# A change to a kernel

A Trainium2 kernel in raw Bass. Each change is traced through the code before it is run; then its result is given, and at the end why.

## The inputs

From the reference program:

~~~python
kernel_name = 'mk_cond_resid_d2_seqx_r8_1a7272'
~~~

The reference program's inputs, by name, type and shape:

~~~text
x: float32 [32, 32, 256]
cond_2048: float32 [32, 256]
L1_cond_ada_w: float32 [256, 1536]
L1_cond_ada_b: float32 [1536]
L1_cond_qkv_w: float32 [256, 6144]
L1_cond_qkv_b: float32 [6144]
L1_cond_out_w: float32 [2048, 256]
L1_cond_out_b: float32 [256]
L1_cond_ffn_w1: float32 [256, 1024]
L1_cond_ffn_b1: float32 [1024]
L1_cond_ffn_w2: float32 [1024, 256]
L1_cond_ffn_b2: float32 [256]
~~~

## The kernel

This version passes the check below. Parts that the changes do not touch are left out, as marked.

~~~python
from contextlib import ExitStack
import concourse.bass as bass
from concourse import mybir
F32 = mybir.dt.float32
F32R = mybir.dt.float32r
ALU = mybir.AluOpType
ACT = mybir.ActivationFunctionType
AX_X = mybir.AxisListType.X
P = 128
HALVES = 2
EPS = 1e-6
def cond_resid_block_kernel(nc, x, cond, ada_w, ada_b, qkv_w, qkv_b, out_w, out_b,
                            ffn_w1, ffn_b1, ffn_w2, ffn_b2, out):
    B, T, C = x.shape
    TOK = B * T
    CT = C // P
    INNER = out_w.shape[0]
    NH = INNER // P
    GH = 4
    NG = NH // GH
    HT = TOK // HALVES
    HB = B // HALVES
    TG = HT // P
    QB = P // T
    MLP = ffn_w1.shape[1]
    MT = MLP // P
    ADA = ada_w.shape[1] // P
    SCALE = float(P) ** -0.5
    PIECE = 512
    UNIT_BANKS = 2 * GH + TG
    assert T == 32 and HT == PIECE and GH * P == PIECE and CT == 2 and MT == 8
    B_QKV, B_ADA = 0, 3 * NH
    B_OUT = B_ADA + ADA
    B_F1 = B_OUT + CT
    B_F2 = B_F1 + MT
# ... lines 36 to 48 stand in the diff
            return ctx.enter_context(nc.sbuf_tensor(name, shape, dt))
        def sem(name):
            return ctx.enter_context(nc.semaphore(name))
        x0 = sb("x0", [P, CT, TOK])
        xc = sb("xc", [P, CT, TOK])
        x1h = sb("x1h", [P, CT, TOK], F32R)
        x1l = sb("x1l", [P, CT, TOK], F32R)
        yacc = sb("yacc", [P, CT, TOK])
        raw = sb("raw", [P, 8 * PIECE])
# ... lines 58 to 70 stand in the diff
        bT = sb("bT", [P, NBIAS])
        condT = sb("condT", [P, CT, B])
        adaT = sb("adaT", [P, ADA, B])
        bg = sb("bg", [P, 3, GH])
        mx = sb("mx", [P, GH * TG])
        sm = sb("sm", [P, GH * TG])
        rc = sb("rc", [P, GH * TG])
        ve = sb("ve", [P, TG])
# ... lines 79 to 99 stand in the diff
        s_const, s_id0, s_zero = sem("constants_set"), sem("ident_zeroed"), sem("pt_zeroed")
# ... lines 101 to 110 stand in the diff
        s_vt = sem("ln_var_transposed")
        s_sc, s_mod, s_x1f = sem("ln_scaled"), sem("ln_normed"), sem("x1_full")
        s_hi, s_lo = sem("x1_high"), sem("x1_low")
        s_whi, s_wlo = sem("weights_high"), sem("weights_low")
        s_proj, s_ev = sem("projections"), sem("projections_copied")
        s_s, s_mx, s_sd, s_e = sem("scores"), sem("score_max"), sem("scores_less_max"), sem("exps")
        s_sum, s_rc, s_pn, s_pt = sem("exp_sums"), sem("sum_recips"), sem("probs"), sem("probs_transposed")
        s_pv, s_ohi, s_olo = sem("attn_out"), sem("attn_out_high"), sem("attn_out_low")
        s_y, s_ya = sem("out_proj"), sem("out_proj_added")
        s_res, s_xs, s_gt = sem("residual_gated"), sem("residuals_summed"), sem("ffn_gated")
        s_f1, s_hf, s_hhi = sem("ffn_hidden"), sem("gelu_done"), sem("hidden_high")
        s_hlo = (sem("hidden_low_even"), sem("hidden_low_odd"))
        s_f2, s_fin, s_ft = sem("ffn_out"), sem("result_ready"), sem("result_transposed")
        s_fe = (sem("result_copied_v"), sem("result_copied_a"))
        s_out = sem("stored")
        def part(t, ct, span):
            return t[:, ct, span[0]:span[0] + span[1]]
        def half(t, ct, n):
            return part(t, ct, (n * HT, HT))
        def by_batch(ap):
            return ap.rearrange("p (b t) -> p b t", t=T)
        def ada(chunk, ct, span):
            b0, nb = span[0] // T, span[1] // T
            return adaT[:, CT * chunk + ct, b0:b0 + nb].unsqueeze(2).to_broadcast([P, nb, T])
        def ln_in(n, ct):
            return part(xc if n < NC else yacc, ct, NORMS[n])
        def ln_c(n, ct):
            return part(yacc if n < NC else x0, ct, NORMS[n])
        def ln_sq(n, ct):
# ... lines 140 to 163 stand in the diff
            def load_group(hg):
                for i in range(3):
                    if not isinstance(hg, int):
                        sp.wait_ge(s_wlo, hg * 8 - 8 + 2 * i + 2)
                    sp.dma_start(raw[:, 1024 * i:1024 * (i + 1)].rearrange("p (k n) -> p k n", k=CT),
                                 qkv_v[:, :, bass.ds(hg * PIECE + i * INNER, PIECE)]).then_inc(s_raw[i], 16)
                if not isinstance(hg, int):
                    sp.wait_ge(s_wlo, hg * 8)
# ... lines 172 to 184 stand in the diff
                load_group(hg)
            w1_v = ffn_w1.rearrange("(k p) n -> p k n", p=P)
            w2_v = ffn_w2.rearrange("(k p) n -> p k n", p=P)
            for i in range(4):
                sp.wait_ge(s_wlo, 8 * (NG - 1) + 2 * i + 2)
                dst = raw[:, 1024 * i:1024 * (i + 1)]
                if i < 2:
                    sp.dma_start(dst, w1_v[:, i, :]).then_inc(s_raw[i], 16)
# ... lines 193 to 195 left out
            for n in range(2 * HALVES):
                sp.wait_ge(s_fe[n % 2], n // 2 + 1)
                sp.dma_start(out_v[:, 2 * n:2 * n + 2, :],
                             otok[:, 0, n, :].rearrange("p (m c) -> p m c", c=C)).then_inc(s_out, 16)
            sp.wait_ge(s_out, 16 * 2 * HALVES)
        @block.gpsimd
        def _(g):
            g.memset(ident[:, :], 0.0).then_inc(s_id0, 1)
            g.wait_ge(s_id0, 1)
            g.affine_select(out=ident[:, :], in_=ident[:, :], compare_op=ALU.not_equal, fill=1.0,
# ... lines 206 to 217 stand in the diff
                    g.wait_ge(s_whi, hg * 8 + (p + 1))
                    g.tensor_tensor(wl[:, cols], raw[:, cols], wh[:, cols].bitcast(F32), ALU.subtract)\
                        .then_inc(s_wlo, 1)
            def rstd(n):
                nt = NORMS[n][1] // P
                g.wait_ge(s_ve, n + 1)
                g.tensor_tensor(rs[:, 0:nt], ve[:, 0:nt], mhalf[:, 0:nt], ALU.pow).then_inc(s_rs, 1)
# ... lines 225 to 232 stand in the diff
            with g.Fori(1, NG - 1) as hg:
                low_parts(hg, range(6, 8))
                low_parts(hg + 1, range(0, 6))
            low_parts(NG - 1, range(6, 8))
            low_parts(NG, range(0, 4))
            rstd(3)
# ... lines 239 to 245 left out
            rstd(4)
            hidden_low(0, 6)
            for m in (0, 2, 4, 6):
                hidden_low(1, m)
# ... lines 250 to 255 stand in the diff
                    cols = slice(PIECE * p, PIECE * (p + 1))
                    if p % 2 == 0:
                        a.wait_ge(s_raw[p // 2], hg * 16 + 16)
                        if not first:
                            if p < 6:
                                a.wait_ge(s_proj, hg * 24 - 8 + 4 * (p // 2))
                            else:
                                a.wait_ge(s_y, hg * 4)
# ... lines 264 to 282 stand in the diff
                        a.wait_ge(s_ev, hg * 24)
                    else:
                        a.wait_ge(s_ohi, hg * 8)
                    a.sem_inc(s_bgfree, 1)
                if isinstance(hg, int) and hg == 0:
                    a.wait_ge(s_btc, 1)
                src = bT[:, B_QKV:B_QKV + 3 * NH].rearrange("p (w g h) -> p w g h", w=3, g=NG)
                a.activation(bg[:, first:first + count, :], src[:, first:first + count, bass.ds(hg, 1), :]
                             .rearrange("p w g h -> p w (g h)"), ACT.Copy).then_inc(s_bg, 1)
            def squares(n):
                for ct in range(CT):
                    a.wait_ge(s_xm, CT * n + ct + 1)
                    a.activation(ln_sq(n, ct), ln_c(n, ct), ACT.Square).then_inc(s_sq, 1)
            def x1_high(n):
                for ct in range(CT):
# ... lines 298 to 311 stand in the diff
                if j < 2 * GH:
                    dst = (q_sb if j < GH else k_sb)[:, j % GH, :]
                    a.activation(dst, src, ACT.Identity, bias=bg[:, j // GH, j % GH:j % GH + 1])\
                        .then_inc(s_ev, 1)
                else:
                    a.activation(v_sb[:, u, j - 2 * GH, :], src, ACT.Copy).then_inc(s_ev, 1)
            def evac_chunk(j):
                chunk, i = divmod(j, 6)
                t0, nt = CHUNKS[chunk]
                a.wait_ge(s_proj, j + 1)
                if i < 4:
# ... lines 323 to 327 left out
                    m.then_inc(s_ev, 1)
                else:
                    a.activation(v_sb[:, 0, t0 // P + i - 4, :], PB[j % 3][:, :], ACT.Copy).then_inc(s_ev, 1)
            def exps(hg, u):
                a.wait_ge(s_sd, hg * 2 + (u + 1))
                a.activation(pe_[:, :], sd[:, :], ACT.Exp, scale=SCALE).then_inc(s_e, 1)
            def o_high(hg, prev, heads):
                for h in heads:
                    a.wait_ge(s_pv, hg * 8 + (4 * prev + h + 1))
                    a.activation(oh[:, h, :], OB[h % 2][:, :], ACT.Identity,
                                 bias=bg[:, 2, h:h + 1]).then_inc(s_ohi, 1)
# ... lines 339 to 351 left out
            def group(hg, last=False):
# ... lines 353 to 370 left out
                o_high(hg, 0, (0, 1))
                evac(hg, 1, 4)
                o_high(hg, 0, (2, 3))
                second_half(hg, last)
            a.wait_ge(s_bg, 1)
            for j in range(UNIT_BANKS):
# ... lines 377 to 392 stand in the diff
            group(NG - 1, last=True)
            o_high(NG, -1, range(GH))
            x1_high(3)
            high_parts(NG, range(6, 8))
            def hidden(n, m):
# ... lines 398 to 400 left out
                a.activation(hf[:, m % 4, :], PB[m % 3][:, :], ACT.Gelu,
                             bias=bT[:, B_F1 + m:B_F1 + m + 1]).then_inc(s_hf, 1)
                a.wait_ge(s_hf, MT * n + m + 1)
                a.activation(hh[:, m, :], hf[:, m % 4, :], ACT.Copy).then_inc(s_hhi, 1)
# ... lines 405 to 408 left out
            x1_high(4)
            for m in range(MT):
                hidden(1, m)
            for n in range(HALVES):
                a.wait_ge(s_ft, 2 * n + 2)
# ... lines 414 to 450 stand in the diff
            def scale_up(n):
                for ct in range(CT):
                    v.wait_ge(s_sq, CT * n + ct + 1)
                    c = by_batch(ln_c(n, ct))
                    v.tensor_tensor(c, c, ada(SCALE1 if n < NC else SCALE2, ct, NORMS[n]), ALU.mult)\
                        .then_inc(s_sc, 1)
            def var_eps(n):
                v.wait_ge(s_var, n + 1)
                if n < 2:
                    nt = NORMS[n][1] // P
                    v.tensor_scalar(ve[:, 0:nt], STAT_BANK[n][:, 0:nt], EPS, None, ALU.add).then_inc(s_ve, 1)
                else:
                    v.transpose(vt[:, :, :], STAT_BANK[n][:, 0:P].rearrange("p (k r) -> p k r", r=T))\
                        .then_inc(s_vt, 1)
                    v.wait_ge(s_vt, n - 1)
                    v.tensor_scalar(ve[:, :], vt[:, :, 0:1].rearrange("p k r -> p (k r)"), EPS, None, ALU.add)\
                        .then_inc(s_ve, 1)
            def norm(n):
                v.wait_ge(s_rb, n + 1)
                v.wait_ge(s_sc, CT * (n + 1))
                for ct in range(CT):
                    v.tensor_tensor(ln_c(n, ct), ln_c(n, ct), RSTD_BANK[n][:, 0:NORMS[n][1]], ALU.mult)\
                        .then_inc(s_mod, 1)
            def shift(n):
                for ct in range(CT):
                    v.wait_ge(s_mod, CT * n + ct + 1)
                    c = by_batch(ln_c(n, ct))
                    v.tensor_tensor(c, c, ada(SHIFT1 if n < NC else SHIFT2, ct, NORMS[n]), ALU.add)\
                        .then_inc(s_x1f, 1)
            def x1_low(n):
                for ct in range(CT):
                    v.wait_ge(s_hi, CT * n + ct + 1)
                    v.tensor_tensor(part(x1l, ct, NORMS[n]), ln_c(n, ct),
                                    part(x1h, ct, NORMS[n]).bitcast(F32), ALU.subtract).then_inc(s_lo, 1)
            def modulation(i):
                (m0, m1), n = ADA_PARTS[i], ADA_PARTS[i][1] - ADA_PARTS[i][0]
                v.wait_ge(s_adap, i + 1)
                v.tensor_tensor(adaT[:, m0:m1, :], ADA_BANKS[i][:, 0:n * B].rearrange("p (m b) -> p m b", b=B),
                                bT[:, B_ADA + m0:B_ADA + m1].unsqueeze(2).to_broadcast([P, n, B]),
                                ALU.add).then_inc(s_adat, 1)
            def one_plus(i, scale):
                v.wait_ge(s_adat, ADA_STEPS[i])
                sc = adaT[:, CT * scale:CT * (scale + 1), :]
                v.tensor_scalar(sc, sc, 1.0, None, ALU.add).then_inc(s_adat, 1)
                v.wait_ge(s_adat, ADA_STEPS[i] + 1)
            def softmax_front(hg, u):
                scores = S_BANK[:, :].rearrange("p (n k) -> p n k", k=T)
                v.wait_ge(s_s, hg * 2 + (u + 1))
                v.tensor_reduce(mx[:, :], scores, AX_X, ALU.max).then_inc(s_mx, 1)
                v.wait_ge(s_mx, hg * 2 + (u + 1))
                v.tensor_tensor(sd[:, :].rearrange("p (n k) -> p n k", k=T), scores,
                                mx[:, :].unsqueeze(2).to_broadcast([P, GH * TG, T]), ALU.subtract)\
                    .then_inc(s_sd, 1)
            def softmax_probs(hg, u):
                e3 = pe_[:, :].rearrange("p (n k) -> p n k", k=T)
                v.wait_ge(s_e, hg * 2 + (u + 1))
                v.tensor_reduce(sm[:, :], e3, AX_X, ALU.add).then_inc(s_sum, 1)
# ... lines 508 to 513 left out
            def softmax_transpose(hg, u, heads=slice(0, GH)):
                v.wait_ge(s_pn, hg * 2 + (u + 1))
                cols = slice(heads.start * TG * T, heads.stop * TG * T)
                for b in range(QB):
                    rows_b = slice(T * b, T * (b + 1))
                    dst = pt[rows_b, u, heads, :, T * b:T * (b + 1)].rearrange("p h g q -> p (h g) q")
                    v.transpose(dst, pn[rows_b, cols].rearrange("p (n k) -> p n k", k=T)).then_inc(s_pt, 1)
            def softmax_back(hg, u):
                softmax_probs(hg, u)
                softmax_transpose(hg, u)
            def o_low(hg, prev, heads):
                group = hg if prev >= 0 else hg - 1
                for h in heads:
                    v.wait_ge(s_ohi, hg * 8 + (4 * prev + h + 1))
                    v.scalar_tensor_tensor(out=ol[:, h, :], in0=OB[h % 2][:, :],
                                           scalar=bT[:, bass.ds(group * GH + (2 * NH + h), 1)],
                                           in1=oh[:, h, :].bitcast(F32), op0=ALU.add, op1=ALU.subtract)\
                        .then_inc(s_olo, 1)
            def add_y(hg, prev, first=False):
                hn = prev % 2
                for ct in range(CT):
                    v.wait_ge(s_y, hg * 4 + (2 * prev + ct + 1))
                    if first:
                        v.tensor_copy(half(yacc, ct, hn), YB[ct][:, :]).then_inc(s_ya, 1)
                    else:
                        v.wait_ge(s_ya, hg * 4 + (2 * prev + ct - 3))
                        v.tensor_tensor(half(yacc, ct, hn), half(yacc, ct, hn), YB[ct][:, :], ALU.add)\
                            .then_inc(s_ya, 1)
            def unit(hg, u, first_y=False):
                o_low(hg, u - 1, range(GH))
# ... lines 544 to 600 stand in the diff
                unit(hg, 0)
                unit(hg, 1)
            unit(NG - 1, 0)
            def residual(n):
                span = NORMS[NC + n]
                for ct in range(CT):
                    v.wait_ge(s_ya, 2 * (2 * (NG - 1) + n) + ct + 1)
                    y = by_batch(half(yacc, ct, n))
                    v.scalar_tensor_tensor(out=y, in0=y, scalar=bT[:, B_OUT + ct:B_OUT + ct + 1],
                                           in1=ada(GATE1, ct, span), op0=ALU.add, op1=ALU.mult).then_inc(s_res, 1)
                for ct in range(CT):
                    v.wait_ge(s_res, CT * n + ct + 1)
                    v.tensor_tensor(half(yacc, ct, n), half(yacc, ct, n), half(xc, ct, n), ALU.add)\
# ... lines 614 to 620 stand in the diff
            add_y(NG - 1, 0)
            residual(0)
            softmax_front(NG - 1, 1)
            centre(3)
# ... lines 625 to 654 left out
            def gated(piece):
                n, ct, bank, toks = FFN2_PIECES[piece]
                span = (n * HT + toks.start, toks.stop - toks.start)
                dst = part(x0, ct, span)
# ... lines 659 to 665 left out
                v.tensor_tensor(dst, dst, part(xc, ct, span), ALU.add).then_inc(s_fin, 1)
            def store_copy(n):
                v.wait_ge(s_ft, 2 * n + 1)
                v.tensor_copy(otok[:, 0, 2 * n, :], S_BANK[:, :]).then_inc(s_fe[0], 1)
# ... lines 670 to 677 left out
            store_copy(1)
        @block.tensor
        def _(pe):
# ... lines 681 to 712 stand in the diff
                m.then_inc(s_mean, 1)
            def var(n):
                pe.wait_ge(s_sq, CT * (n + 1))
# ... lines 716 to 726 left out
            def spread(n):
                pe.wait_ge(s_rs, n + 1)
                for k in range(NORMS[n][1] // P):
                    if n < 2:
                        dst = RSTD_BANK[n][:, k * P:(k + 1) * P]
                    else:
                        dst = RSTD_BANK[n][:, :].rearrange("p (t k r) -> p k t r", t=TG, r=T)[:, k]
                    m = pe.matmul(dst, rs[:, k:k + 1].to_broadcast([P, P]), ident[:, :], start=True, stop=True)
                m.then_inc(s_rb, 1)
            def modulation(i):
                m0, m1 = ADA_PARTS[i]
                for c in range(m0, m1):
                    for kt in range(CT):
                        m = pe.matmul(ADA_BANKS[i][:, (c - m0) * B:(c - m0 + 1) * B],
# ... lines 741 to 768 stand in the diff
                pe.matmul(dst, wh[:, w_cols], a_lo, start=False, stop=False)
                return pe.matmul(dst, wh[:, w_cols], a_hi, start=False, stop=stop)
            def v_tile(dst, t0):
                tk = slice(t0, t0 + P)
# ... lines 773 to 778 left out
            def project(hg, u, js):
                toks = slice(u * HT, (u + 1) * HT)
                for j in js:
                    if j % GH == 0:
                        pe.wait_ge(s_wlo, hg * 8 + (2 * (j // GH) + 2))
                    pe.wait_ge(s_ev, hg * 24 + (12 * u + j - 2))
                    dst = PB[j % 3][:, :]
                    if j < 2 * GH:
                        for kt in range(CT):
                            c0 = 1024 * (j // GH) + PIECE * kt + P * (j % GH)
# ... lines 789 to 793 left out
            def project_chunk(chunk, banks_of):
                t0, nt = CHUNKS[chunk]
                toks = slice(t0, t0 + nt)
                for i in banks_of:
# ... lines 798 to 800 left out
                    if j >= 3:
                        pe.wait_ge(s_ev, j - 2)
                    if i < 4:
                        for h in range(2):
                            for kt in range(CT):
                                c0 = 1024 * (i // 2) + PIECE * kt + P * (2 * (i % 2) + h)
# ... lines 807 to 811 left out
            def scores(hg, u):
                pe.wait_ge(s_ev, hg * 24 + (12 * u + (2 * GH if not (isinstance(hg, int) and hg + u == 0) else 10)))
                if not (isinstance(hg, int) and hg + u == 0):
                    pe.wait_ge(s_sd, hg * 2 + u)
                for h in range(GH):
                    for t in range(TG):
                        for b in range(QB):
                            c = t * P + b * T
                            m = pe.matmul(S_BANK[b * T:(b + 1) * T, (h * TG + t) * T:(h * TG + t + 1) * T],
                                          q_sb[:, h, c:c + T], k_sb[:, h, c:c + T], start=True, stop=True)
                m.then_inc(s_s, 1)
            def attend(hg, prev, h, first=False):
                hn = prev % 2
                if h == 0:
                    pe.wait_ge(s_pt, hg * 8 + (4 * prev + 4))
                    pe.wait_ge(s_ev, hg * 24 + (12 * prev + 12))
# ... lines 828 to 833 left out
            def out_proj(hg, prev, h, first=False):
                pe.wait_ge(s_olo, hg * 8 + (4 * prev + h + 1))
                if h == 0:
                    pe.wait_ge(s_wlo, (hg if prev >= 0 else hg - 1) * 8 + 8)
                    if not first:
                        pe.wait_ge(s_ya, hg * 4 + 2 * prev)
                for ct in range(CT):
                    c0 = 3072 + C * h + P * ct
# ... lines 842 to 857 stand in the diff
                    mean(3)
                project(hg, u, (9, 10, 11))
                if last:
# ... lines 861 to 899 stand in the diff
            unit(NG - 1, 0)
            unit(NG - 1, 1, last=True)
            attend(NG, -1, 0)
            attend(NG, -1, 1)
            pe.wait_ge(s_sd, 2 * NG)
# ... lines 905 to 911 left out
            def ffn1(n, tiles):
                if 0 in tiles:
                    pe.wait_ge(s_lo, CT * (NC + n + 1))
                    pe.wait_ge(s_wlo, 8 * NG + 4)
                toks = slice(n * HT, (n + 1) * HT)
                for i in tiles:
                    if i >= 3 or n:
                        pe.wait_ge(s_hf, MT * n + max(i - 2, 0))
                    for kt in range(CT):
                        c0 = MLP * kt + P * i
# ... lines 922 to 924 left out
            def ffn2(piece, k):
                n, ct, bank, toks = FFN2_PIECES[piece]
                pe.wait_ge(s_hlo[k % 2], (MT * n + k) // 2 + 1)
                c0 = 2048 + C * k + P * ct
# ... lines 929 to 978 left out
    for i, (shape, dtype) in enumerate(_OUTS):
# ... lines 980 to 985 left out
~~~

## The check

Each version is built for the chip and then run in the instruction-level simulator with its race detector on. The run must end, and the outputs must be finite and agree with the reference within bounds. A version can fail by a data race, a semaphore race, a deadlock, NaN or inf, wrong values, a read of memory that it has not written, or a refusal by the build. The simulator fills memory that was never written with NaN and refuses most reads of bytes that still belong to an earlier tile.

## Change 1, to the kernel above

~~~diff
--- before.py
+++ after.py
@@ -36,13 +36,13 @@
     NBIAS = B_F2 + CT
     SHIFT1, SCALE1, GATE1, SHIFT2, SCALE2, GATE2 = range(6)
     ADA1 = 2 * CT
-    PE_LAGS = [[0] + list(range(6, 17)), [0] + list(range(3, 18)), [0] + list(range(8, 15))]
-    DVE_LAGS = [[j for j in range(1, T) if j not in lags] for lags in PE_LAGS]
-    DIAG_LAGS = PE_LAGS[0] + sorted(set(PE_LAGS[1] + PE_LAGS[2]) - set(PE_LAGS[0]))
-    ND = len(DIAG_LAGS) * CT
-    DVE_STEPS = [sum(CT * (len(d) + 1) for d in DVE_LAGS[:n]) for n in range(4)]
     CHUNKS = [(0, HT // 2), (HT // 2, HT // 2), (HT, HT)]
     NC = len(CHUNKS)
+    XCH = HT // 2
+    NX = TOK // XCH
+    XB_B = XCH // T
+    SLOTS = C // QB
+    CBLK = SLOTS // NX
     NORMS = CHUNKS + [(0, HT), (HT, HT)]
     with ExitStack() as ctx:
         def sb(name, shape, dt=F32):
@@ -58,13 +58,19 @@
         wh = sb("wh", [P, 8 * PIECE], F32R)
         wl = sb("wl", [P, 8 * PIECE], F32R)
         pool = sb("pool", [P, 16 * PIECE])
+        with nc.sbuf_tensor("conv_out", [P, SLOTS, B], F32) as conv_out:
+            pass
         pt = sb("pt", [P, HALVES, GH, TG, P])
+        with nc.sbuf_tensor("adaw", [P, CT, ada_w.shape[1]], F32) as adaw:
+            pass
         oh = sb("oh", [P, GH, HT], F32R)
         ol = sb("ol", [P, GH, HT], F32R)
         sd = sb("sd", [P, PIECE])
         pe_ = sb("pexp", [P, PIECE])
         pn = sb("pnorm", [P, PIECE])
         ident = sb("ident", [P, P])
+        pick = sb("pick", [P, 2, CT, T])
+        zrows = sb("zrows", [T - 1, C])
         ones = sb("ones", [P, P])
         rows = sb("rows", [NBIAS, P])
         crow = sb("crow", [B, C])
@@ -79,21 +85,23 @@
         rs = sb("rs", [P, TG])
         mhalf = sb("mhalf", [P, TG])
         vt = sb("vt", [P, TG, T])
-        with nc.sbuf_tensor("diag", [P, ND, P], F32) as diag, \
-                nc.sbuf_tensor("adaw", [P, CT, ada_w.shape[1]], F32) as adaw:
+        with nc.sbuf_tensor("toep", [T, T, C], F32) as toep:
             pass
         hh = sb("hh", [P, MT, HT], F32R)
         hl = sb("hl", [P, MT, HT], F32R)
         q_sb = pool[:, 0:2048].rearrange("p (h t) -> p h t", h=GH)
         k_sb = pool[:, 2048:4096].rearrange("p (h t) -> p h t", h=GH)
         v_sb = pool[:, 4096:8192].rearrange("p (s g n) -> p s g n", s=HALVES, g=TG)
-        xtok = pool[:, 6144:8192].rearrange("p (n c) -> p n c", c=C)
+        xs = pool[0:T, :].rearrange("p (b c) -> p b c", c=C)
         hf = q_sb
         sq2 = k_sb
         otok = v_sb
         banks = [ctx.enter_context(nc.psum_tensor(f"bank{i}", [P, 512], F32)) for i in range(8)]
         PB, S_BANK, OB, YB = banks[0:3], banks[3], banks[4:6], banks[6:8]
-        s_x = [sem(f"x_chunk{n}_loaded") for n in range(NC)]
+        XB, CB = PB + YB[0:1], [S_BANK, OB[0], OB[1], YB[1]]
+        cond_pad = nc.dram_tensor("cond_padded", [2 * T - 1, C], F32)
+        s_x, s_toep = sem("x_loaded"), sem("toeplitz_loaded")
+        s_zr, s_pad = sem("zero_rows_set"), sem("cond_padded_written")
         s_row = [sem("cond_loaded"), sem("biases_loaded")]
         s_adaw = [sem("adaw_first_loaded"), sem("adaw_rest_loaded")]
         s_raw = [sem(f"raw_{n}_loaded") for n in ("q", "k", "v", "o")]
@@ -101,10 +109,10 @@
         s_condt, s_cond = sem("cond_transposed"), sem("cond_copied")
         s_bt, s_btc = sem("biases_transposed"), sem("biases_copied")
         s_bgfree, s_bg = sem("group_biases_free"), sem("group_biases_copied")
-        s_xt = sem("x_transposed")
-        s_xe = [sem(f"x_chunk{n}_copied") for n in range(NC)]
-        s_diag = [sem("diagonals_by_scalar"), sem("diagonals_by_gpsimd")]
-        s_cpe, s_cdve = sem("conv_pe_done"), sem("conv_dve_steps")
+        s_cv = sem("conv_blocks")
+        s_co = (sem("conv_copied_by_scalar"), sem("conv_copied_by_vector"))
+        s_sel = sem("conv_turned")
+        s_xc = (sem("xc_copied_by_scalar"), sem("xc_copied_by_vector"))
         s_adap, s_adat = sem("ada_product"), sem("ada_steps")
         s_in, s_mean, s_xm, s_sq = sem("ln_input"), sem("ln_mean"), sem("ln_centred"), sem("ln_squares")
         s_var, s_ve, s_rs, s_rb = sem("ln_var"), sem("ln_var_eps"), sem("ln_rstd"), sem("ln_rstd_spread")
@@ -140,24 +148,19 @@
             if n < NC:
                 return part(x0, ct, NORMS[n])
             return half(x0, ct, 1) if n == NC else sq2[:, ct, :]
-        CONV_BANKS = [PB[0:2], YB, YB]
-        STAT_BANK = [S_BANK, S_BANK, S_BANK, YB[0], OB[0]]
-        RSTD_BANK = [S_BANK, S_BANK, S_BANK, S_BANK, OB[0]]
-        ADA_PARTS = [(0, ADA1), (ADA1, 2 * ADA1), (2 * ADA1, ADA)]
-        ADA_BANKS = [PB[2], PB[0], PB[1]]
-        ADA_STEPS = [1, 3, 4]
+        STAT_BANK = [S_BANK, OB[0], OB[1], YB[0], OB[0]]
+        RSTD_BANK = [S_BANK, OB[0], OB[1], S_BANK, OB[0]]
+        ADA_PARTS = [(0, ADA1), (ADA1, ADA)]
+        ADA_BANKS = [YB[1], YB[0]]
+        ADA_STEPS = [1, 3]
         ALL, FRONT, BACK = slice(0, HT), slice(0, HT // 2), slice(HT // 2, HT)
         FFN2_PIECES = [(0, 0, YB[0][:, ALL], ALL), (0, 1, YB[1][:, ALL], ALL), (1, 0, YB[0][:, ALL], ALL),
                        (1, 1, YB[1][:, FRONT], FRONT), (1, 1, PB[0][:, FRONT], BACK)]
-        x_v = x.rearrange("(n q) t c -> (q t) n c", q=QB)
         out_v = out.rearrange("(n q) t c -> (q t) n c", q=QB)
         qkv_v = qkv_w.rearrange("(k p) n -> p k n", p=P)
         block = ctx.enter_context(nc.Block())
         @block.sync
         def _(sp):
-            def load_x(n):
-                t0, nt = CHUNKS[n][0] // P, CHUNKS[n][1] // P
-                sp.dma_start(xtok[:, t0:t0 + nt, :], x_v[:, t0:t0 + nt, :]).then_inc(s_x[n], 16)
             def load_adaw(i, c0, c1):
                 sp.dma_start(adaw[:, :, c0:c1], ada_w.rearrange("(k p) n -> p k n", p=P)[:, :, c0:c1])\
                     .then_inc(s_adaw[i], 16)
@@ -172,13 +175,11 @@
                 sp.dma_start(raw[:, 3072:4096].rearrange("p (h n) -> p h n", h=GH),
                              out_w[bass.ds(hg * PIECE, PIECE), :].rearrange("(h p) n -> p h n", p=P))\
                     .then_inc(s_raw[3], 16)
-            load_x(0)
-            load_x(1)
+            sp.dma_start(xs, x.rearrange("b t c -> t b c")).then_inc(s_x, 16)
+            sp.wait_ge(s_pad, 32)
+            sp.dma_start(toep[:, :, :].rearrange("p u c -> p (u c)"),
+                         bass.AP(cond_pad, 0, [[C, T], [1, T * C]])).then_inc(s_toep, 16)
             load_adaw(0, 0, ADA1 * P)
-            load_x(2)
-            for at, src in ((B_QKV, qkv_b), (B_ADA, ada_b), (B_OUT, out_b), (B_F1, ffn_b1), (B_F2, ffn_b2)):
-                n = src.shape[0] // P
-                sp.dma_start(rows[at:at + n, :], src.rearrange("(n p) -> n p", p=P)).then_inc(s_row[1], 16)
             load_group(0)
             load_adaw(1, ADA1 * P, ADA * P)
             with sp.Fori(1, NG) as hg:
@@ -206,12 +207,12 @@
                             base=0, pattern=[[-1, P]], channel_multiplier=1).then_inc(s_const, 1)
             g.memset(ones[:, :], 1.0 / C).then_inc(s_const, 1)
             g.memset(mhalf[:, :], -0.5).then_inc(s_const, 1)
-            g.wait_ge(s_const, 3)
-            g.wait_ge(s_cond, 1)
-            for n in range(1, ND, 2):
-                j, ct = DIAG_LAGS[n // CT], n % CT
-                g.tensor_scalar(diag[:, n, :], ident[:, :], condT[:, ct, T - 1 - j:T - j], 0.0,
-                                ALU.mult, ALU.add).then_inc(s_diag[1], 1)
+            g.memset(pick[:, :, :, :], 0.0).then_inc(s_id0, 1)
+            g.wait_ge(s_id0, 2)
+            g.affine_select(out=pick[:, :, :, :], in_=pick[:, :, :, :], compare_op=ALU.not_equal, fill=1.0,
+                            base=1 - T, pattern=[[-T, 2], [-2 * T, CT], [1, T]], channel_multiplier=1)\
+                .then_inc(s_const, 1)
+            g.wait_ge(s_const, 4)
             def low_parts(hg, pieces):
                 for p in pieces:
                     cols = slice(PIECE * p, PIECE * (p + 1))
@@ -225,8 +226,9 @@
             low_parts(0, range(0, 2))
             rstd(0)
             low_parts(0, range(2, 6))
+            rstd(1)
+            g.wait_ge(s_sel, NX)
             g.memset(pt[:, :, :, :, :], 0.0).then_inc(s_zero, 1)
-            rstd(1)
             low_parts(0, range(6, 8))
             rstd(2)
             low_parts(1, range(0, 6))
@@ -250,6 +252,12 @@
         @block.scalar
         def _(a):
             a.dma_start(crow[:, :], cond).then_inc(s_row[0], 16)
+            a.dma_start(cond_pad[0:T, :], cond).then_inc(s_pad, 16)
+            a.wait_ge(s_zr, 1)
+            a.dma_start(cond_pad[T:2 * T - 1, :], zrows[:, :]).then_inc(s_pad, 16)
+            for at, src in ((B_QKV, qkv_b), (B_ADA, ada_b), (B_OUT, out_b), (B_F1, ffn_b1), (B_F2, ffn_b2)):
+                n = src.shape[0] // P
+                a.dma_start(rows[at:at + n, :], src.rearrange("(n p) -> n p", p=P)).then_inc(s_row[1], 16)
             def high_parts(hg, pieces):
                 first = isinstance(hg, int) and hg == 0
                 for p in pieces:
@@ -264,19 +272,14 @@
                     a.activation(wh[:, cols], raw[:, cols], ACT.Copy).then_inc(s_whi, 1)
             a.wait_ge(s_const, 3)
             a.activation(rs[:, :], mhalf[:, :], ACT.Copy)
-            a.wait_ge(s_cond, 1)
-            for n in range(0, ND, 2):
-                j, ct = DIAG_LAGS[n // CT], n % CT
-                a.activation(diag[:, n, :], ident[:, :], ACT.Copy,
-                             scale=condT[:, ct, T - 1 - j:T - j]).then_inc(s_diag[0], 1)
-                if n == 6:
-                    a.wait_ge(s_xt, 2)
-                    for c in range(CT):
-                        a.activation(part(x0, c, CHUNKS[1]), OB[1][:, 256 * c:256 * (c + 1)], ACT.Copy)\
-                            .then_inc(s_xe[1], 1)
-            for ct in range(CT):
-                a.wait_ge(s_xt, 3 + ct)
-                a.activation(part(x0, ct, CHUNKS[2]), YB[ct][:, :], ACT.Copy).then_inc(s_xe[2], 1)
+            def conv_copy(k):
+                a.wait_ge(s_cv, k + 1)
+                a.activation(conv_out[:, CBLK * k:CBLK * (k + 1), :],
+                             CB[k][:, :].rearrange("p (s b) -> p s b", b=B), ACT.Copy).then_inc(s_co[0], 1)
+            def xc_copy(n):
+                a.wait_ge(s_sel, n + 1)
+                a.activation(xc[:, :, XCH * n:XCH * (n + 1)],
+                             XB[n][:, :].rearrange("p (k t) -> p k t", k=CT), ACT.Copy).then_inc(s_xc[0], 1)
             def group_biases(hg, first, count):
                 if not (isinstance(hg, int) and hg == 0):
                     if first == 0:
@@ -298,14 +301,17 @@
                     a.wait_ge(s_x1f, CT * n + ct + 1)
                     a.activation(part(x1h, ct, NORMS[n]), ln_c(n, ct), ACT.Copy).then_inc(s_hi, 1)
             a.wait_ge(s_bt, 1)
-            a.activation(bT[:, :], PB[2][:, 0:NBIAS], ACT.Copy).then_inc(s_btc, 1)
-            high_parts(0, range(0, 2))
+            a.activation(bT[:, :], CB[2][:, 0:NBIAS], ACT.Copy).then_inc(s_btc, 1)
+            conv_copy(0)
+            conv_copy(2)
+            xc_copy(0)
+            xc_copy(2)
             squares(0)
-            high_parts(0, range(2, 4))
+            high_parts(0, range(0, 4))
             group_biases(0, 0, 3)
-            high_parts(0, range(4, 5))
+            squares(1)
             x1_high(0)
-            high_parts(0, range(5, 6))
+            high_parts(0, range(4, 6))
             def evac(hg, u, j):
                 a.wait_ge(s_proj, hg * 24 + (12 * u + j + 1))
                 src = PB[j % 3][:, :]
@@ -377,16 +383,19 @@
                 if j == UNIT_BANKS - 1:
                     exps(0, 0)
                 evac_chunk(j)
-                if j == 0:
-                    squares(1)
-                if j == 4:
+                if j == 1:
                     x1_high(1)
-            high_parts(0, range(6, 8))
-            squares(2)
-            o_high(0, 0, range(GH))
-            x1_high(2)
-            for j in range(5):
+                if j == 3:
+                    squares(2)
+                if j == 7:
+                    x1_high(2)
+                if j == 8:
+                    high_parts(0, range(6, 8))
+            for j in range(4):
                 evac(0, 1, j)
+            o_high(0, 0, (0, 1))
+            evac(0, 1, 4)
+            o_high(0, 0, (2, 3))
             second_half(0)
             with a.Fori(1, NG - 1) as hg:
                 group(hg)
@@ -414,37 +423,29 @@
                 a.activation(otok[:, 0, 2 * n + 1, :], OB[1][:, :], ACT.Copy).then_inc(s_fe[1], 1)
         @block.vector
         def _(v):
+            v.memset(zrows[:, :], 0.0).then_inc(s_zr, 1)
             v.wait_ge(s_condt, 1)
-            v.tensor_copy(condT[:, :, :], S_BANK[:, 0:CT * B].rearrange("p (k b) -> p k b", k=CT))\
+            v.tensor_copy(condT[:, :, :], CB[3][:, 0:CT * B].rearrange("p (k b) -> p k b", k=CT))\
                 .then_inc(s_cond, 1)
-            v.wait_ge(s_xt, 1)
-            for ct in range(CT):
-                v.tensor_copy(part(x0, ct, CHUNKS[0]), OB[0][:, 256 * ct:256 * (ct + 1)]).then_inc(s_xe[0], 1)
-            def conv(n, i0, i1):
-                for i in range(i0, i1):
-                    j = DVE_LAGS[n][i]
-                    for ct in range(CT):
-                        xs = by_batch(part(x0, ct, CHUNKS[n]))
-                        acc = by_batch(part(xc, ct, CHUNKS[n]))
-                        w = condT[:, ct, T - 1 - j:T - j]
-                        if i == 0:
-                            v.scalar_tensor_tensor(out=acc[:, :, j:], in0=xs[:, :, :T - j], scalar=w,
-                                                   in1=xs[:, :, j:], op0=ALU.mult, op1=ALU.add).then_inc(s_cdve, 1)
-                            v.tensor_copy(acc[:, :, 0:j], xs[:, :, 0:j]).then_inc(s_cdve, 1)
-                        else:
-                            v.wait_ge(s_cdve, DVE_STEPS[n] + (2 * (ct + 1) if i == 1 else CT * i + ct + 1))
-                            v.scalar_tensor_tensor(out=acc[:, :, j:], in0=xs[:, :, :T - j], scalar=w,
-                                                   in1=acc[:, :, j:], op0=ALU.mult, op1=ALU.add).then_inc(s_cdve, 1)
-            def conv_sum(n):
-                nt = CHUNKS[n][1]
-                v.wait_ge(s_cdve, DVE_STEPS[n + 1])
-                for ct in range(CT):
-                    v.wait_ge(s_cpe, CT * n + ct + 1)
-                    acc = part(xc, ct, CHUNKS[n])
-                    v.tensor_tensor(acc, acc, CONV_BANKS[n][ct][:, 0:nt], ALU.add).then_inc(s_in, 1)
+            def conv_copy(k):
+                v.wait_ge(s_cv, k + 1)
+                v.tensor_copy(conv_out[:, CBLK * k:CBLK * (k + 1), :],
+                              CB[k][:, :].rearrange("p (s b) -> p s b", b=B)).then_inc(s_co[1], 1)
+            def xc_copy(n):
+                v.wait_ge(s_sel, n + 1)
+                v.tensor_copy(xc[:, :, XCH * n:XCH * (n + 1)],
+                              XB[n][:, :].rearrange("p (k t) -> p k t", k=CT)).then_inc(s_xc[1], 1)
+            def xc_ready(n):
+                if n != 1:
+                    v.wait_ge(s_xc[0], 1 if n == 0 else 2)
+                if n != 0:
+                    v.wait_ge(s_xc[1], n)
             def centre(n):
                 v.wait_ge(s_mean, n + 1)
-                v.wait_ge(s_in, CT * (n + 1))
+                if n < NC:
+                    xc_ready(n)
+                else:
+                    v.wait_ge(s_in, CT * (n - NC + 1))
                 for ct in range(CT):
                     v.tensor_tensor(ln_c(n, ct), ln_in(n, ct), STAT_BANK[n][:, 0:NORMS[n][1]], ALU.subtract)\
                         .then_inc(s_xm, 1)
@@ -544,57 +545,38 @@
                 add_y(hg, u - 1, first_y)
                 softmax_front(hg, u)
                 softmax_back(hg, u)
-            v.wait_ge(s_cond, 1)
-            v.wait_ge(s_xe[0], CT)
-            conv(0, 0, len(DVE_LAGS[0]))
-            conv_sum(0)
+            conv_copy(1)
+            conv_copy(3)
+            xc_copy(1)
+            xc_copy(3)
             centre(0)
             v.wait_ge(s_btc, 1)
             modulation(0)
             one_plus(0, SCALE1)
-            v.wait_ge(s_xe[1], CT)
-            conv(1, 0, 1)
+            scale_up(0)
+            centre(1)
             var_eps(0)
-            scale_up(0)
-            conv(1, 1, 3)
+            scale_up(1)
             norm(0)
             shift(0)
-            conv(1, 3, 5)
             x1_low(0)
-            conv(1, 5, len(DVE_LAGS[1]))
-            conv_sum(1)
-            v.wait_ge(s_xe[2], CT)
-            conv(2, 0, 1)
-            centre(1)
-            conv(2, 1, 2)
-            scale_up(1)
             var_eps(1)
-            conv(2, 2, 4)
             norm(1)
             shift(1)
-            conv(2, 4, 5)
             x1_low(1)
-            conv(2, 5, len(DVE_LAGS[2]))
+            centre(2)
+            scale_up(2)
+            var_eps(2)
+            norm(2)
+            shift(2)
+            x1_low(2)
+            modulation(1)
+            one_plus(1, SCALE2)
             softmax_front(0, 0)
             softmax_probs(0, 0)
             v.wait_ge(s_zero, 1)
             softmax_transpose(0, 0)
-            conv_sum(2)
-            centre(2)
-            o_low(0, 0, (0, 1))
-            scale_up(2)
-            var_eps(2)
-            o_low(0, 0, (2,))
-            norm(2)
-            shift(2)
-            o_low(0, 0, (3,))
-            x1_low(2)
-            modulation(1)
-            modulation(2)
-            add_y(0, 0, first=True)
-            one_plus(2, SCALE2)
-            softmax_front(0, 1)
-            softmax_back(0, 1)
+            unit(0, 1, first_y=True)
             unit(1, 0, first_y=True)
             unit(1, 1)
             with v.Fori(2, NG - 1) as hg:
@@ -614,7 +596,7 @@
                         .then_inc(s_in, 1)
             def residual_sum(n):
                 for ct in range(CT):
-                    v.wait_ge(s_in, CT * (NC + n) + ct + 1)
+                    v.wait_ge(s_in, CT * n + ct + 1)
                     v.tensor_tensor(half(xc, ct, n), half(xc, ct, n), half(yacc, ct, n), ALU.add)\
                         .then_inc(s_xs, 1)
             o_low(NG - 1, 0, range(GH))
@@ -681,32 +663,48 @@
             pe.wait_ge(s_const, 1)
             pe.wait_ge(s_row[0], 16)
             for ct in range(CT):
-                m = pe.transpose(S_BANK[:, B * ct:B * (ct + 1)], crow[:, ct * P:(ct + 1) * P], ident[0:B, 0:B])
+                m = pe.transpose(CB[3][:, B * ct:B * (ct + 1)], crow[:, ct * P:(ct + 1) * P], ident[0:B, 0:B])
             m.then_inc(s_condt, 1)
-            for n in range(2):
-                t0, nt = CHUNKS[n][0] // P, CHUNKS[n][1] // P
-                pe.wait_ge(s_x[n], 16)
-                for ct in range(CT):
-                    for t in range(nt):
-                        c0 = ct * nt * P + t * P
-                        m = pe.transpose(OB[n][:, c0:c0 + P], xtok[:, t0 + t, ct * P:(ct + 1) * P], ident[:, :])
-                m.then_inc(s_xt, 1)
-            def conv(n, i0, i1):
-                nt, last = CHUNKS[n][1], len(PE_LAGS[n]) - 1
-                for i in range(i0, i1):
-                    j = PE_LAGS[n][i]
-                    for ct in range(CT):
-                        d = DIAG_LAGS.index(j)
-                        pe.wait_ge(s_diag[ct], d + 1)
-                        xs = by_batch(part(x0, ct, CHUNKS[n]))
-                        dst = by_batch(CONV_BANKS[n][ct][:, 0:nt])
-                        m = pe.matmul(dst[:, :, j:], diag[:, CT * d + ct, :], xs[:, :, :T - j],
-                                      start=(i == 0), stop=(i == last))
-                        if i == last:
-                            m.then_inc(s_cpe, 1)
+            pe.wait_ge(s_x, 16)
+            for n in range(NX):
+                for i in range(CT * XB_B):
+                    ct, b = divmod(i, XB_B)
+                    pe.matmul(XB[n][:, T * i:T * (i + 1)], xs[:, XB_B * n + b, P * ct:P * (ct + 1)], ident[0:T, 0:T],
+                              start=(i == 0), stop=False, skip_group_check=True)
+            pe.wait_ge(s_row[1], 16 * 5)
+            pe.transpose(CB[2][:, 0:NBIAS], rows[:, :], ident[0:NBIAS, 0:NBIAS]).then_inc(s_bt, 1)
+            def conv(k):
+                if k == 2:
+                    pe.wait_ge(s_btc, 1)
+                if k == 3:
+                    pe.wait_ge(s_cond, 1)
+                for s in range(CBLK):
+                    for j in range(QB):
+                        c = SLOTS * j + CBLK * k + s
+                        m = pe.matmul(CB[k][T * j:T * (j + 1), B * s:B * (s + 1)], toep[:, :, c], xs[:, :, c],
+                                      start=True, stop=True)
+                m.then_inc(s_cv, 1)
+            def turn(n):
+                if n == 0:
+                    pe.wait_ge(s_co[0], 2)
+                    pe.wait_ge(s_co[1], 2)
+                    pe.wait_ge(s_const, 4)
+                tiles = XB[n][:, :].rearrange("p (k b t) -> p k b t", k=CT, b=XB_B)
+                for b in range(XB_B):
+                    for h in range(2):
+                        m = pe.matmul(tiles[SLOTS * h:SLOTS * (h + 1), :, b, :], conv_out[:, :, XB_B * n + b],
+                                      pick[:, h, :, :], start=False, stop=(b == XB_B - 1), skip_group_check=True)
+                m.then_inc(s_sel, 1)
+            pe.wait_ge(s_toep, 16)
+            for k in range(NX):
+                conv(k)
             def mean(n):
-                pe.wait_ge(s_const, 2)
-                pe.wait_ge(s_in, CT * (n + 1))
+                if n >= NC:
+                    pe.wait_ge(s_in, CT * (n - NC + 1))
+                if n in (0, 2):
+                    pe.wait_ge(s_xc[0], n // 2 + 1)
+                if n in (1, 2):
+                    pe.wait_ge(s_xc[1], n)
                 for ct in range(CT):
                     m = pe.matmul(STAT_BANK[n][:, 0:NORMS[n][1]], ones[:, :], ln_in(n, ct),
                                   start=(ct == 0), stop=(ct == CT - 1))
@@ -741,28 +739,18 @@
                                       adaw[:, kt, c * P:(c + 1) * P], condT[:, kt, :],
                                       start=(kt == 0), stop=(kt == CT - 1))
                 m.then_inc(s_adap, 1)
-            pe.wait_ge(s_xe[0], CT)
-            conv(0, 0, 4)
-            pe.wait_ge(s_x[2], 16)
-            for ct in range(CT):
-                for t in range(TG):
-                    m = pe.transpose(YB[ct][:, t * P:(t + 1) * P], xtok[:, TG + t, ct * P:(ct + 1) * P], ident[:, :])
-                m.then_inc(s_xt, 1)
-            conv(0, 4, 8)
-            pe.wait_ge(s_row[1], 16 * 5)
-            pe.transpose(PB[2][:, 0:NBIAS], rows[:, :], ident[0:NBIAS, 0:NBIAS]).then_inc(s_bt, 1)
-            conv(0, 8, len(PE_LAGS[0]))
+            turn(0)
+            turn(1)
+            mean(0)
+            turn(2)
+            turn(3)
             pe.wait_ge(s_adaw[0], 16)
-            pe.wait_ge(s_btc, 1)
             modulation(0)
-            mean(0)
-            pe.wait_ge(s_xe[1], CT)
-            pe.wait_ge(s_xe[2], CT)
-            conv(1, 0, 2)
             var(0)
-            conv(1, 2, 4)
+            mean(1)
             spread(0)
-            conv(1, 4, len(PE_LAGS[1]))
+            var(1)
+            mean(2)
             def three(dst, w_cols, act, start, stop):
                 a_hi, a_lo = act
                 pe.matmul(dst, wl[:, w_cols], a_hi, start=start, stop=False)
@@ -842,16 +830,16 @@
                     m = three(YB[ct][:, :], slice(c0, c0 + P), (oh[:, h, :], ol[:, h, :]), h == 0, h == GH - 1)
                     if h == GH - 1:
                         m.then_inc(s_y, 1)
-            def unit(hg, u, last=False):
+            def unit(hg, u, first=False, last=False):
                 project(hg, u, range(0, 4))
-                attend(hg, u - 1, 0)
-                attend(hg, u - 1, 1)
+                attend(hg, u - 1, 0, first)
+                attend(hg, u - 1, 1, first)
                 project(hg, u, (4,))
-                attend(hg, u - 1, 2)
-                out_proj(hg, u - 1, 0)
-                attend(hg, u - 1, 3)
+                attend(hg, u - 1, 2, first)
+                out_proj(hg, u - 1, 0, first)
+                attend(hg, u - 1, 3, first)
                 for h in (1, 2, 3):
-                    out_proj(hg, u - 1, h)
+                    out_proj(hg, u - 1, h, first)
                 project(hg, u, (5, 6, 7, 8))
                 scores(hg, u)
                 if last:
@@ -861,39 +849,22 @@
                     var(3)
             pe.wait_ge(s_lo, CT)
             pe.wait_ge(s_adat, 2)
-            project_chunk(0, (0,))
-            mean(1)
-            project_chunk(0, (1, 2))
-            var(1)
-            project_chunk(0, (3,))
+            project_chunk(0, (0, 1))
             spread(1)
-            project_chunk(0, (4, 5))
-            conv(2, 0, 4)
+            project_chunk(0, (2, 3, 4, 5))
             pe.wait_ge(s_lo, CT * 2)
-            project_chunk(1, range(0, 5))
+            project_chunk(1, (0,))
+            var(2)
+            project_chunk(1, (1, 2))
+            spread(2)
+            project_chunk(1, (3, 4))
             scores(0, 0)
             project_chunk(1, (5,))
-            conv(2, 4, len(PE_LAGS[2]))
             pe.wait_ge(s_adaw[1], 16)
-            pe.wait_ge(s_ev, UNIT_BANKS)
             modulation(1)
-            pe.wait_ge(s_sd, 1)
-            mean(2)
-            attend(0, 0, 0, True)
-            attend(0, 0, 1, True)
-            var(2)
-            modulation(2)
-            attend(0, 0, 2, True)
-            out_proj(0, 0, 0, True)
-            spread(2)
-            attend(0, 0, 3, True)
-            for h in (1, 2, 3):
-                out_proj(0, 0, h, True)
             pe.wait_ge(s_lo, CT * 3)
-            pe.wait_ge(s_adat, ADA_STEPS[2])
-            project(0, 1, range(0, 9))
-            scores(0, 1)
-            project(0, 1, (9, 10, 11))
+            pe.wait_ge(s_adat, ADA_STEPS[1])
+            unit(0, 1, first=True)
             with pe.Fori(1, NG - 1) as hg:
                 unit(hg, 0)
                 unit(hg, 1)
~~~

### Trace

1. Hunks in order.
 - Setup: lag lists go; XCH, NX, XB_B, SLOTS, CBLK arrive.
 - SBUF: `conv_out` overlays `pt`, `adaw` overlays `oh`/`ol`, `toep` overlays `hh`/`hl`; `pick` and `zrows` are new.
 - Views and banks: `xs` over all of `pool`; `XB` = PB0, PB1, PB2, YB0; `CB` = S_BANK, OB0, OB1, YB1; DRAM `cond_pad`.
 - Semaphores: `s_cv`, `s_co`, `s_sel`, `s_xc`, `s_toep`, `s_zr`, `s_pad`; per-chunk x and diagonal ones go.
 - STAT/RSTD/ADA tables: chunk norms use S_BANK, OB0, OB1; two modulation parts.
 - sync: x and Toeplitz loads; bias loads move to scalar.
 - gpsimd: builds `pick`; `rstd(1)` moves up, a wait on `s_sel` precedes the `pt` memset.
 - scalar: padding DMAs, new copies, reordered `high_parts`, `squares`, `x1_high`.
 - vector: DVE convolution removed, copies added, norms placed before softmax; `s_in` recounted.
 - tensor: convolution by Toeplitz matmuls, `turn`, reordered norms and projections.

2. Sizes: T=32, HT=512, TOK=1024, B=32, C=256, so QB=4, XCH=256, NX=4, XB_B=8, SLOTS=64, CBLK=16. `xs` is 32·256 = 8192 floats, exactly `pool`. `toep` is 32·256 = 8192 floats, exactly `hh`+`hl` (4096 each). `conv_out` is 2048 of `pt`'s 4096; `adaw` is 2·1536 = 3072 of 4096. The true growth is `pick` 512 B and `zrows` 1 KiB, which is small.

3. Does the Toeplitz form give the old convolution? `bass.AP(cond_pad, 0, [[C, T], [1, T * C]])` makes toep[s,u,c] = cond_pad[s+u,c], top row 62 of 63. Both cond_pad DMAs are counted by `sp.wait_ge(s_pad, 32)`, the zero rows behind `s_zr`. Output row u sums cond_pad[s+u]·x[s]; with u = 31−t the tap is 31−(t−s), the old `T - 1 - j`, and s>t meets zero rows. It agrees.

4. Does `pick` undo the reversal? The select is zero at p = 31+32h+64k−t. `conv_out` row 32j+u holds channel 64j+slot; the output partition 64h+slot of ct=k is channel 128k+64h+slot, so j=2k+h. With u=31−t, p matches. The `turn(0)` wait on `s_const` 4 covers `pick`, and also `ones` for `mean`.

5. Accumulation in XB: only i=0 has `start`, over 128 partitions. The Trainium skill's PSUM page says that this clears the bits of the whole bank on the written quadrants; later columns overwrite and set, so `turn` with `start=False` adds. The x residual, formerly `in1=xs`, is thereby kept. CB matmuls each start and stop alone, and cleared bits leave other columns' data intact.

6. Bank reuse: is CB[3] still being read as condT when conv(3) writes? `pe.wait_ge(s_cond, 1)` closes it; CB[2] has `s_btc`. XB[3]=YB0 is read by vector `xc_copy(3)`; `mean(2)` waits `s_xc[1]` ≥ 2 before `modulation(1)` writes YB0. YB1 for `modulation(0)` is free by `s_co[1]` ≥ 2.

7. Overlays: `pt` is zeroed after `g.wait_ge(s_sel, NX)`, when all turns have read `conv_out`. `adaw` is last read by `modulation(1)`, before the attends that release `o_high`. `xs` is read last by convs, before the `s_proj` that releases evacuation into `pool`.

8. Reordering means each engine's waits must be walked. First norm: scalar copies 0, 2, then squares(0) waits centre(0), which waits mean(0). PE var(0) follows s_sq 2; gpsimd low pieces 0,1 need s_whi 2, given by `high_parts(0, range(0, 4))` after squares(0); rstd(0) follows. spread(0), norm(0), shift(0) proceed, then scalar x1_high(0).

9. Second norm: `centre(1)` follows `mean(1)`; squares(1) is issued before x1_high(0). rstd(1) comes after low pieces 2..5, which need s_whi 6. Scalar provides 5 and 6 with `high_parts(0, range(4, 6))` after x1_high(0), which needs only shift(0). PE projects j=0,1, then spread(1); scalar after j=1 does x1_high(1), which needs shift(1). This closes.

10. Third norm, scalar: evac 0..3, then squares(2), needing s_xm 6 from centre(2); vector reaches it after x1_low(1), with mean(2) issued earlier. This closes, and scalar goes on to evac 4..7. PE issues j=6, var(2) (s_sq 6), then j=7 and j=8. Project j=8 waits `s_ev` ≥ 6, met by evac 5. PE then issues spread(2), which holds at `pe.wait_ge(s_rs, n + 1)` = 3.

11. Who gives s_rs 3? Only `rstd` increments it, so rstd(2) must run. The gpsimd order is `rstd(1)`, the wait on `s_sel`, the memset, `low_parts(0, range(6, 8))`, then `rstd(2)`. Piece 6 waits `g.wait_ge(s_whi, hg * 8 + (p + 1))` = 7.

12. Who gives s_whi 7? Only scalar's `high_parts`. So far it issued pieces 0..3 and 4..5, making s_whi 6. Pieces 6 and 7 now stand under `if j == 8:`, after `if j == 7: x1_high(2)`. Does x1_high(2) need rstd(2)? It waits `a.wait_ge(s_x1f, CT * n + ct + 1)` = 5. shift(0) and shift(1) give 4; the fifth is shift(2), which waits s_mod 5 from norm(2), which waits `v.wait_ge(s_rb, n + 1)` = 3. That third s_rb is spread(2)'s.

13. The cycle: scalar at x1_high(2) waits vector shift(2); vector at norm(2) waits PE spread(2); PE waits gpsimd rstd(2); gpsimd at low piece 6 waits scalar high piece 6, which is queued behind x1_high(2). Could another path supply a link? The remaining `high_parts` calls are later on scalar, and the other `rstd` and `spread` calls are later on their own queues. The old order had `high_parts(0, range(6, 8))` before `squares(2)` and `x1_high(2)`, so it lacked this cycle.

14. Remaining places, briefly: the `s_in` recount is consistent, with `s_in` now incremented only from the residuals and waited as CT·(n−NC+1). The omitted `project_chunk` wait lines can only add delay before this point and cannot open the cycle. Nothing found in steps 2 to 7 fails sooner.

15. Forecast: four engines stop on each other in the third layer-norm chunk, on every schedule, since each queue holds its blocked wait ahead of the needed increment. No earlier race, illegal operand or space fault was found, so a deadlock is expected first.

Verdict before the run: it deadlocks (chance of passing: 3 in 100).

### Result

The version deadlocked.

~~~text
DeadlockException: Deadlock detected!
simulate(): machine quiescent with 61 timeline(s) still parked — deadlock:
  core 0 I-151: parked on SemWait { wait: SyncWait { sync_type: semaphore, id: 143, ant_name: Some("weights_high"), wait_mode: sem_ge_imm, wait_value: Some(7), wait_reg: None }, receive_overhead_ns: 35 }
  core 0 I-1799: parked on SemWait { wait: SyncWait { sync_type: semaphore, id: 135, ant_name: Some("ln_rstd"), wait_mode: sem_ge_imm, wait_value: Some(3), wait_reg: None }, receive_overhead_ns: 29 }
[cut]
~~~

## Trying a fix

Step 13 names this cycle. `weights_high` at 7 is `low_parts` on piece 6; `ln_rstd` at 3 is `spread(2)`. With the gpsimd order kept, the scalar queue must supply pieces 6 and 7 before its blocked `x1_high(2)`, so the call moves ahead of it, within j == 7.

~~~diff
--- before.py
+++ after.py
@@ -389,7 +389,6 @@
                     squares(2)
                 if j == 7:
+                    high_parts(0, range(6, 8))
                     x1_high(2)
-                if j == 8:
-                    high_parts(0, range(6, 8))
             for j in range(4):
                 evac(0, 1, j)
~~~

Pieces 6 and 7 of group 0 need only `s_raw[3]`, so `low_parts`, `rstd(2)`, `spread(2)`, `norm(2)` and `shift(2)` can follow, and `x1_high(2)` ends. Counts and space stay the same. Later, `exps(0, 0)` waits behind vector `modulation(1)`, but the tensor queue reaches that after j = 11, needing only `s_ev` 9. The remaining risk is a race or wrong value that the deadlock hid. Chance of passing: 87 in 100.

The patched version passed the check.

The run confirms that the reported waits are satisfied and that no second fault shows; the patched version was not run on a chip. The patch cures the cycle by order alone. It gives up placing pieces 6 and 7 behind `x1_high(2)` and `evac_chunk(8)`. Issuing them before `squares(2)` would also serve. "needing only `s_ev` 9" is false of the tensor queue: `scores(0, 0)` stands before `project_chunk(1, (5,))` and waits for `s_ev` 10. The scalar queue supplies that count, since `evac_chunk(0)` to `evac_chunk(9)` stand ahead of `exps(0, 0)`. The 9 is the printed wait `pe.wait_ge(s_ev, j - 2)` at j = 11; other lines of `project_chunk` are left out, so the try rests partly on them.

## Why change 1 failed

The deciding rule, from the code, is that a wait holds everything queued behind it, so an increment must not stand behind work that depends on it. Before change 1, Scalar issued `high_parts(0, range(6, 8))` before `squares(2)` and `x1_high(2)`. A chip would hang too (not run): the Trainium skill's page on debugging hangs lists unsatisfiable semaphore waits as a cause.

The trace in hindsight. Steps 10 to 13 decided it. Step 13 is false in "the other `rstd` and `spread` calls are later on their own queues": `rstd(0)`, `rstd(1)`, `spread(0)` and `spread(1)` come earlier and give only counts 1 and 2, so the cycle stands. The claims in step 14 about `s_in` and the `project_chunk` waits rest partly on left-out lines. The trace named no second fault. The patched version, which changes only where the scalar queue issues pieces 6 and 7, settles for the simulator that the reuse and layout closed in steps 2 to 7 pass.

To carry over. When a change moves work later on one engine's queue, list the semaphore counts it supplies and check that no other queue waits for them ahead of an increment the moved work's new predecessors need.
